# A change to a kernel

A Trainium2 kernel in Tile for eight cores. Each change is traced through the code before it is run; then its result is given, and at the end why.

## The inputs

From the reference program:

~~~python
kernel_name = 'mk_macaron_d1_jaxref_r8_f2414e'
~~~

The reference program's inputs, by name, type and shape, before any split over the cores:

~~~text
L0_attn_X: bfloat16 [1, 2048, 128]
L0_attn_Wq: bfloat16 [128, 1024]
L0_attn_bq: bfloat16 [1024]
L0_attn_Wk: bfloat16 [128, 1024]
L0_attn_Wv: bfloat16 [128, 1024]
L0_attn_Wproj: bfloat16 [1024, 128]
L0_attn_bproj: bfloat16 [128]
L0_attn_Wr: bfloat16 [128, 160]
L0_attn_br: bfloat16 [160]
L0_attn_b_nd: bfloat16 [10, 128]
L0_ffn_W_router: bfloat16 [128, 8]
L0_ffn_W_gate: bfloat16 [8, 128, 256]
L0_ffn_b_gate: bfloat16 [8, 256]
L0_ffn_W_up: bfloat16 [8, 128, 256]
L0_ffn_b_up: bfloat16 [8, 256]
L0_ffn_W_out: bfloat16 [8, 256, 128]
L0_ffn_b_out: bfloat16 [8, 128]
~~~

## The kernel

This version passes the check below.

~~~python
import contextlib
import numpy as np
import concourse.bass as bass
import concourse.tile as tile
from concourse import mybir
from concourse.libnrt import PhysicalAddress, get_dma_mask_from_physical, logical_to_physical_core_id
F32 = mybir.dt.float32
F16 = mybir.dt.float16
BF = mybir.dt.bfloat16
U32 = mybir.dt.uint32
AF = mybir.ActivationFunctionType
OP = mybir.AluOpType
AX = mybir.AxisListType
EPS = 1e-5
POOL_K = (6, 9, 12)
NEG = -60000.0
def input_shard_spec():
    return {"L0_attn_X": (None, ("core_a", "core_b", "hbm"), None)}
def route(arm, rank):
    phys = logical_to_physical_core_id(arm.logical - arm.logical % 8 + rank, arm.node_id_4)
    pa = PhysicalAddress.from_phys(phys, node_id=arm.node_id_4)
    return dict(pid=pa.pnc, routing_id=pa.rid, dma_engine_mask=get_dma_mask_from_physical(int(arm) % 128, phys))
def arrivals(arm, rank):
    phys = logical_to_physical_core_id(arm.logical - arm.logical % 8 + rank, arm.node_id_4)
    return get_dma_mask_from_physical(phys, int(arm) % 128).bit_count()
def kernel(tc, ins, outs):
    nc = tc.nc
    out = outs[0]
    V, S, G, PE, SP = nc.vector, nc.scalar, nc.gpsimd, nc.tensor, nc.sync
    flag_np = np.ones((8, 128), np.float32)
    flag_np[0] = 0.0
    flag_d = nc.inline_tensor(flag_np, name="flagc")
    c16 = np.zeros((128, 268), np.float16)
    c16[:, 0:128] = np.eye(128)
    c16[:, 128:136] = np.arange(8)[None]
    for j in range(2):
        for h in range(4):
            for n in range(10):
                c16[64 * j + 10 * h + n, 136 + h] = 1.0
                c16[n, 140 + 64 * j + 10 * h + n] = 1.0
    c16_d = nc.inline_tensor(c16, name="c16c")
    with (
        tc.sbuf_pool(name="const", bufs=1) as cp,
        tc.sbuf_pool(name="work", bufs=2) as wp,
        tc.psum_pool(name="ps", bufs=1) as pp,
        contextlib.ExitStack() as stack,
    ):
        stack.enter_context(tc.manual_schedule())
        def psA(shape, dt=F32):
            return pp.tile(shape, dt, name="psA", tag="a", bufs=4)
        def psB(shape, dt=F32):
            return pp.tile(shape, dt, name="psB", tag="b", bufs=2)
        def psC(shape, dt=F32):
            return pp.tile(shape, dt, name="psC", tag="c", bufs=1)
        psF = pp.tile([128, 512], F32, name="psF", tag="f", bufs=1)
        zer = cp.tile([128, 512], BF, name="zer")
        V.memset(zer[:], 0.0)
        def fill(n):
            for _ in range(n):
                PE.matmul(psF[:], lhsT=zer[:, 0:128], rhs=zer[:], start=True, stop=True)
        xin = cp.tile([128, 2, 128], BF, name="xin")
        wg = cp.tile([128, 8, 256], BF, name="wg")
        wu = cp.tile([128, 8, 256], BF, name="wu")
        wo = cp.tile([128, 8, 2, 128], BF, name="wo")
        Wg, Wu, Wo = ins["L0_ffn_W_gate"], ins["L0_ffn_W_up"], ins["L0_ffn_W_out"]
        cst = cp.tile([128, 268], F16, name="cst")
        ident = cst[:, 0:128]
        iota = cst[:, 128:136]
        raw1 = cp.tile([16, 256], BF, name="raw1")
        raw2 = cp.tile([10, 128], BF, name="raw2")
        wr = cp.tile([128, 8], BF, name="wr")
        bout = cp.tile([8, 128], BF, name="bout")
        bpr = cp.tile([1, 128], BF, name="bpr")
        bnd = cp.tile([10, 128], BF, name="bnd")
        wrp = cp.tile([128, 4, 64], BF, name="wrp")
        flag = cp.tile([128, 1], F32, name="flag")
        wq = cp.tile([128, 1024], BF, name="wq")
        wk = cp.tile([128, 1024], BF, name="wk")
        wv = cp.tile([128, 1024], BF, name="wv")
        wp_ = cp.tile([128, 8, 128], BF, name="wproj")
        S.dma_start(out=cst[:], in_=c16_d[:, :])
        SP.dma_start(out=xin[:], in_=ins["L0_attn_X"][0, :, :].rearrange("(b p) d -> p b d", p=128))
        S.preload_act_table_set("silu_and_others")
        S.dma_start(out=wg[:, 0:4, :], in_=Wg[0:4, :, :].rearrange("e d m -> d e m"))
        S.dma_start(out=wu[:, 0:4, :], in_=Wu[0:4, :, :].rearrange("e d m -> d e m"))
        G.dma_start(out=raw1[0:8, :], in_=ins["L0_ffn_b_gate"][:, :])
        G.dma_start(out=raw1[8:16, :], in_=ins["L0_ffn_b_up"][:, :])
        G.dma_start(out=wr[:], in_=ins["L0_ffn_W_router"][:, :])
        SP.dma_start(out=wg[:, 4:8, :], in_=Wg[4:8, :, :].rearrange("e d m -> d e m"))
        SP.dma_start(out=wu[:, 4:8, :], in_=Wu[4:8, :, :].rearrange("e d m -> d e m"))
        SP.dma_start(out=wo[:], in_=Wo[:, :, :].rearrange("e (p c) d -> p e c d", c=2))
        G.dma_start(out=bout[:], in_=ins["L0_ffn_b_out"][:, :])
        G.dma_start(out=raw2[0:8, :], in_=ins["L0_attn_bq"][:].rearrange("(c m) -> c m", m=128))
        G.memset(wrp[:], 0.0)
        epst = cp.tile([128, 1], F32, name="epst")
        mh = cp.tile([128, 3], F32, name="mh")
        V.memset(epst[:], EPS)
        V.memset(mh[:], -0.5)
        ident32 = cp.tile([128, 128], F32, name="ident32")
        V.tensor_copy(out=ident32[:], in_=ident)
        identb = cp.tile([16, 16], BF, name="identb")
        V.tensor_copy(out=identb[:], in_=ident[0:16, 0:16])
        ones = cp.tile([1, 128], BF, name="ones")
        V.memset(ones[:], 1.0)
        every = cp.tile([128, 8, 256], BF, name="every")
        xTh = cp.tile([128, 128], F16, name="xTh")
        Vx = cp.tile([128, 3, 16, 65], F16, name="Vx")
        V.memset(Vx[:, 1:3, :, 64:65], 1.0)
        NG = 4
        HG = 4
        ROW = 256 * HG
        RB = 128 * ROW
        E = [cp.tile([128, 2, 256, HG], F16, name=f"E{g}") for g in range(NG)]
        negt = cp.tile([128, 512], F16, name="negt")
        dsk = [nc.dram_tensor(f"dsk{g}", [2 * RB], F16) for g in range(NG)]
        bias = cp.tile([128, 2, 16], F32, name="bias")
        bq8 = cp.tile([128, 10], F32, name="bq8")
        brr = cp.tile([128, 2], F32, name="brr")
        wr32 = cp.tile([128, 8], F32, name="wr32")
        BD = cp.tile([128, 128, 4], BF, name="BD")
        def early_consts():
            ps = psC([128, 2, 16], BF)
            for c in range(2):
                PE.transpose(ps[:, c, :], raw1[:, c::2], identb[:])
            V.tensor_copy(out=bias[:], in_=ps[:])
        def late_loads():
            SP.dma_start(out=wrp[:, :, 0:40], in_=ins["L0_attn_Wr"][:, :].rearrange("e (g f) -> e g f", g=4))
            SP.dma_start(out=wk[:], in_=ins["L0_attn_Wk"][:, :])
            SP.dma_start(out=wq[:], in_=ins["L0_attn_Wq"][:, :])
            SP.dma_start(out=wv[:], in_=ins["L0_attn_Wv"][:, :])
            pid = SP.partition_id()
            SP.dma_start(out=flag[:], in_=flag_d[bass.ds(pid, 1), :].rearrange("r p -> (r p)").unsqueeze(1))
            SP.dma_start(out=wp_[:], in_=ins["L0_attn_Wproj"][:, :].rearrange("(c p) d -> p c d", p=128))
            G.memset(negt[:], NEG)
            G.dma_start(out=bnd[:], in_=ins["L0_attn_b_nd"][:, :])
            G.dma_start(out=raw3[:].rearrange("r (g f) -> r g f", g=2)[:, :, 0:40],
                        in_=ins["L0_attn_br"][:].rearrange("(r g f) -> r g f", r=2, g=2))
            G.dma_start(out=bpr[:], in_=ins["L0_attn_bproj"][:].unsqueeze(0))
            G.memset(every[:], 0.0)
            for g in range(NG):
                G.memset(E[g][:, :, 0, :], NEG)
                SP.dma_start(out=bass.AP(dsk[g], 512, [[ROW, 128], [RB, 2], [1, 512]]),
                             in_=negt[:].unsqueeze(1).to_broadcast([128, 2, 512]))
        raw3 = cp.tile([2, 128], BF, name="raw3")
        V.memset(raw3[:], 0.0)
        bndx = cp.tile([128, 128], F16, name="bndx")
        def late_consts():
            ps = psC([128, 10], BF)
            PE.transpose(ps[:, 0:8], raw2[0:8, :], identb[0:8, 0:8])
            PE.transpose(ps[:, 8:10], raw3[:], identb[0:2, 0:2])
            V.tensor_scalar(out=bq8[:, 0:8], in0=ps[:, 0:8], scalar1=0.125, scalar2=None, op0=OP.mult)
            V.tensor_copy(out=brr[:], in_=ps[:, 8:10])
            ps = psC([128, 128])
            PE.matmul(ps[:], lhsT=cst[0:10, 140:268], rhs=bnd[:], start=True, stop=True)
            S.activation(out=bndx[:], in_=ps[:], func=AF.Copy)
        def late_bd():
            for h in range(4):
                G.tensor_scalar(out=BD[:, :, h], in0=bndx[:, ::-1], scalar1=hm32[:, h:h + 1], scalar2=None, op0=OP.mult)
        hm32 = cp.tile([128, 4], F32, name="hm32")
        V.tensor_copy(out=hm32[:], in_=cst[:, 136:140])
        def ln_stats(xa, b, mv, nm):
            st = wp.tile([128, 6], F32, name="st" + nm, bufs=3)
            V.bn_stats(out=st[:], in_=xa[b])
            V.bn_aggr(out=mv[:, b, :], in_=st[:])
        def ln_rstd(mv, rs, b0, nb):
            V.tensor_scalar(out=rs[:, b0:b0 + nb], in0=mv[:, b0:b0 + nb, 1], scalar1=EPS, scalar2=None, op0=OP.add)
            G.tensor_tensor(out=rs[:, b0:b0 + nb], in0=rs[:, b0:b0 + nb], in1=mh[:, 0:nb], op=OP.pow)
        def ln_norm(xa, b, mv, rs, dst):
            V.tensor_scalar(out=dst, in0=xa[b], scalar1=mv[:, b, 0:1], scalar2=rs[:, b:b + 1],
                            op0=OP.subtract, op1=OP.mult)
        def router_mm(xT32, nb):
            pl = psC([128, nb, 8])
            for b in range(nb):
                PE.matmul(pl[:, b, :], lhsT=xT32[:, b, :], rhs=wr32[:], start=(b == 0), stop=(b == nb - 1))
            return pl
        def router_steps(pl, nb, nm, W, scale=1.0):
            lg = wp.tile([128, nb, 8], F32, name="lg" + nm)
            m8 = wp.tile([128, nb, 8], F32, name="m8" + nm)
            ix = wp.tile([128, nb, 8], U32, name="ix" + nm)
            df = wp.tile([128, nb, 9], F32, name="df" + nm)
            den = wp.tile([128, nb, 9], F32, name="den" + nm)
            ex = wp.tile([128, nb, 9], F32, name="ex" + nm)
            sm = wp.tile([128, nb, 1], F32, name="sm" + nm)
            w2 = wp.tile([128, nb, 2], F32, name="w2" + nm)
            ixf = wp.tile([128, nb, 2], F32, name="ixf" + nm)
            w = wp.tile([128, nb, 8], F32, name="w" + nm)
            wt = wp.tile([128, nb, 8], F32, name="wt" + nm)
            wh = wp.tile([128, nb, 8], F16, name="wh" + nm)
            def s0():
                V.tensor_copy(out=lg[:], in_=pl[:])
                for b in range(nb):
                    V.max(out=m8[:, b, :], in_=lg[:, b, :])
                for b in range(nb):
                    V.max_index(out=ix[:, b, :], in_max=m8[:, b, :], in_values=lg[:, b, :])
                G.tensor_tensor(out=df[:, :, 0:8], in0=lg[:], in1=m8[:, :, 0:1].to_broadcast([128, nb, 8]),
                                op=OP.subtract)
                G.tensor_tensor(out=df[:, :, 8:9], in0=m8[:, :, 1:2], in1=m8[:, :, 0:1], op=OP.subtract)
            def s1():
                S.activation(out=df[:], in_=df[:], func=AF.Tanh, scale=0.5)
                G.tensor_scalar(out=den[:], in0=df[:], scalar1=-1.0, scalar2=1.0, op0=OP.mult, op1=OP.add)
                G.tensor_scalar(out=ex[:], in0=df[:], scalar1=1.0, scalar2=None, op0=OP.add)
            def s2():
                V.reciprocal(out=den[:], in_=den[:])
                G.tensor_tensor(out=ex[:], in0=ex[:], in1=den[:], op=OP.mult)
                G.tensor_copy(out=ixf[:], in_=ix[:, :, 0:2])
            def s3():
                V.reduce_sum(out=sm[:], in_=ex[:, :, 0:8], axis=AX.X)
                G.tensor_scalar(out=sm[:], in0=sm[:], scalar1=1e-8, scalar2=1.0, op0=OP.mult, op1=OP.add)
                G.tensor_tensor(out=sm[:], in0=sm[:], in1=ex[:, :, 8:9], op=OP.add)
                for i, m in ((0, w), (1, wt)):
                    for b in range(nb):
                        G.tensor_scalar(out=m[:, b, :], in0=iota, scalar1=ixf[:, b, i:i + 1], scalar2=None,
                                        op0=OP.is_equal)
            def s4():
                V.reciprocal(out=w2[:, :, 0:1], in_=sm[:])
                if scale != 1.0:
                    V.tensor_scalar(out=w2[:, :, 0:1], in0=w2[:, :, 0:1], scalar1=scale, scalar2=None, op0=OP.mult)
                G.tensor_tensor(out=w2[:, :, 1:2], in0=ex[:, :, 8:9], in1=w2[:, :, 0:1], op=OP.mult)
                for i, m in ((0, w), (1, wt)):
                    G.tensor_tensor(out=m[:], in0=m[:], in1=w2[:, :, i:i + 1].to_broadcast([128, nb, 8]), op=OP.mult)
                G.tensor_tensor(out=w[:], in0=w[:], in1=wt[:], op=OP.add)
                G.tensor_copy(out=wh[:], in_=w[:])
            W["w"], W["wh"] = w, wh
            return [s0, s1, s2, s3, s4]
        def ffn_b(xa, nm, mv, rs, hook0):
            nb = 2
            xh = wp.tile([128, nb, 128], F32, name="xh" + nm, bufs=1)
            xT = cp.tile([128, nb, 128], F16, name="xT" + nm)
            xT32 = cp.tile([128, nb, 128], F32, name="xT32" + nm)
            pt = psA([128, 256])
            for b in range(nb):
                ln_norm(xa, b, mv, rs, xh[:, b, :])
                PE.transpose(pt[:, b * 128:b * 128 + 128], xh[:, b, :], ident32[:])
            V.tensor_copy(out=xT[:].rearrange("p b t -> p (b t)"), in_=pt[:])
            S.activation(out=xT32[:].rearrange("p b t -> p (b t)"), in_=pt[:], func=AF.Copy)
            hook0()
            ys = wp.tile([128, nb, 8, 128], F16, name="ys" + nm, bufs=1)
            hT = wp.tile([128, 16, 256], F16, name="hT" + nm, bufs=1)
            xTf = xT[:].rearrange("p b t -> p (b t)")
            W = {}
            def gu_mm(k):
                e, c = divmod(k, 2)
                pg = psA([128, 2, 256])
                PE.matmul(pg[:, 0, :], lhsT=wg[:, e, c::2], rhs=xTf, start=True, stop=False)
                PE.matmul(pg[:, 1, :], lhsT=wu[:, e, c::2], rhs=xTf, start=False, stop=True)
                return pg
            def gu_act(k, pg):
                e, c = divmod(k, 2)
                sl = wp.tile([128, 256], F16, name="sl" + nm, bufs=4)
                S.activation(out=sl[:], in_=pg[:, 0, :], func=AF.Silu, bias=bias[:, c, e:e + 1], scale=1.0)
                if k in POOL_K:
                    up = wp.tile([128, 256], F16, name="up" + nm, bufs=2)
                    S.activation(out=up[:], in_=pg[:, 1, :], func=AF.Identity, bias=bias[:, c, 8 + e:9 + e])
                    G.tensor_tensor(out=hT[:, k, :], in0=up[:], in1=sl[:], op=OP.mult)
                    return
                V.scalar_tensor_tensor(out=hT[:, k, :], in0=pg[:, 1, :], scalar=bias[:, c, 8 + e:9 + e], in1=sl[:],
                                       op0=OP.add, op1=OP.mult)
            def y_mm(b, half):
                py = psB([128, 4, 128])
                for e in range(4):
                    for c in range(2):
                        k = 2 * (4 * half + e) + c
                        PE.matmul(py[:, e, :], lhsT=hT[:, k, b * 128:b * 128 + 128], rhs=wo[:, 4 * half + e, c, :],
                                  start=(e == 0 and c == 0), stop=(c == 1 and e == 3))
                return py
            def y_act(b, half, py, es):
                for e in es:
                    S.activation(out=ys[:, b, 4 * half + e, :], in_=py[:, e, :], func=AF.Copy,
                                 scale=W["w"][:, b, 4 * half + e:4 * half + e + 1])
            def y_dve(b, half, py, e0):
                V.tensor_tensor(out=ys[:, b, 4 * half + e0:4 * half + 4, :], in0=py[:, e0:4, :],
                                in1=W["w"][:, b, 4 * half + e0:4 * half + 4].unsqueeze(2)
                                .to_broadcast([128, 4 - e0, 128]), op=OP.mult)
            def fin_a(b):
                pz = psA([128, 128])
                PE.matmul(pz[:], lhsT=W["wT"][:, b, :], rhs=bout[:], start=True, stop=False)
                for e in range(4):
                    PE.matmul(pz[:], lhsT=ident, rhs=ys[:, b, e, :], start=False, stop=False)
                return pz
            def fin_b(b, pz):
                for e in range(4, 8):
                    PE.matmul(pz[:], lhsT=ident, rhs=ys[:, b, e, :], start=False, stop=(e == 7))
            steps = []
            q = [gu_mm(0), gu_mm(1), gu_mm(2)]
            py = {}
            for k in range(16):
                if k + 3 < 16:
                    q.append(gu_mm(k + 3))
                if k == 0:
                    steps = router_steps(router_mm(xT32, nb), nb, nm, W)
                gu_act(k, q.pop(0))
                if 1 <= k <= 5:
                    steps[k - 1]()
                if k == 8:
                    py[1] = y_mm(1, 0)
                if k == 10:
                    py[0] = y_mm(0, 0)
                if k == 11:
                    y_dve(1, 0, py[1], 0)
                    pw = psC([8, nb, 128], F16)
                    for b in range(nb):
                        PE.transpose(pw[:, b, :], W["wh"][:, b, :], ident)
                if k == 13:
                    wT = wp.tile([8, nb, 128], F16, name="wT" + nm)
                    S.activation(out=wT[:], in_=pw[:], func=AF.Copy)
                    W["wT"] = wT
                    y_dve(0, 0, py[0], 2)
            y_act(0, 0, py[0], (0, 1))
            p1 = fin_a(1)
            py1 = y_mm(1, 1)
            p0 = fin_a(0)
            py0 = y_mm(0, 1)
            for b, p in ((1, py1), (0, py0)):
                y_act(b, 1, p, (0, 1))
                y_dve(b, 1, p, 2)
            fin_b(1, p1)
            fin_b(0, p0)
            return p0, p1
        def ffn_a(xa, nm, mv, rs, hook0, mid):
            nb = 2
            xh = wp.tile([128, nb, 128], F32, name="xh" + nm, bufs=1)
            xT = cp.tile([128, nb, 128], F16, name="xT" + nm)
            xL = cp.tile([128, nb, 128], F16, name="xL" + nm)
            xT32 = cp.tile([128, nb, 128], F32, name="xT32" + nm)
            pt = psA([128, 256])
            for b in range(nb):
                ln_norm(xa, b, mv, rs, xh[:, b, :])
                PE.transpose(pt[:, b * 128:b * 128 + 128], xh[:, b, :], ident32[:])
            xTf, xLf, x32f = [t[:].rearrange("p b t -> p (b t)") for t in (xT, xL, xT32)]
            V.tensor_copy(out=xTf, in_=pt[:])
            S.activation(out=x32f, in_=pt[:], func=AF.Copy)
            V.tensor_tensor(out=xLf, in0=x32f, in1=xTf, op=OP.subtract)
            hook0()
            hT = wp.tile([128, 16, 256], F16, name="hT" + nm, bufs=1)
            hL = wp.tile([128, 16, 256], F16, name="hL" + nm, bufs=1)
            W = {}
            def gu_mm(k):
                e, c = divmod(k, 2)
                pg = psA([128, 2, 256])
                for i, x in ((0, xTf), (1, xLf)):
                    PE.matmul(pg[:, 0, :], lhsT=wg[:, e, c::2], rhs=x, start=(i == 0), stop=False)
                    PE.matmul(pg[:, 1, :], lhsT=wu[:, e, c::2], rhs=x, start=False, stop=(i == 1))
                return pg
            def gu_act(k, pg):
                e, c = divmod(k, 2)
                sl = wp.tile([128, 256], F32, name="sl" + nm, bufs=3)
                h32 = wp.tile([128, 256], F32, name="h32" + nm, bufs=3)
                S.activation(out=sl[:], in_=pg[:, 0, :], func=AF.Silu, bias=bias[:, c, e:e + 1], scale=1.0)
                V.scalar_tensor_tensor(out=h32[:], in0=pg[:, 1, :], scalar=bias[:, c, 8 + e:9 + e], in1=sl[:],
                                       op0=OP.add, op1=OP.mult)
                return h32
            def h_split(k, h32):
                S.activation(out=hT[:, k, :], in_=h32[:], func=AF.Copy)
                G.tensor_tensor(out=hL[:, k, :], in0=h32[:], in1=hT[:, k, :], op=OP.subtract)
            def y_mm(b, e0, n, py):
                for e in range(e0, e0 + n):
                    for i, h in ((0, hT), (1, hL)):
                        for c in range(2):
                            PE.matmul(py[:, e - e0, :], lhsT=h[:, 2 * e + c, b * 128:b * 128 + 128],
                                      rhs=wo[:, e, c, :], start=(e == e0 and i + c == 0),
                                      stop=(e == e0 + n - 1 and i + c == 2))
            acc = [None, None]
            def y_acc(b, e, src):
                t = wp.tile([128, 128], F32, name=f"acc{b}" + nm, bufs=2)
                V.scalar_tensor_tensor(out=t[:], in0=src, scalar=W["w"][:, b, e:e + 1],
                                       in1=xa[b] if acc[b] is None else acc[b], op0=OP.mult, op1=OP.add)
                acc[b] = t[:]
            q = [gu_mm(0), gu_mm(1), gu_mm(2)]
            hs = {}
            for k in range(16):
                if k + 3 < 16:
                    q.append(gu_mm(k + 3))
                if k == 0:
                    steps = router_steps(router_mm(xT32, nb), nb, nm, W, 0.5)
                hs[k] = gu_act(k, q.pop(0))
                if k >= 1:
                    h_split(k - 1, hs.pop(k - 1))
                if 1 <= k <= 5:
                    steps[k - 1]()
                if k in (6, 7):
                    mid[k - 6]()
                if k == 9:
                    pw = psC([8, nb, 128], F16)
                    for b in range(nb):
                        PE.transpose(pw[:, b, :], W["wh"][:, b, :], ident)
                    wT = wp.tile([8, nb, 128], F16, name="wT" + nm)
                    S.activation(out=wT[:], in_=pw[:], func=AF.Copy)
                if k == 10:
                    pz = psC([128, nb, 128])
                    for b in range(nb):
                        PE.matmul(pz[:, b, :], lhsT=wT[:, b, :], rhs=bout[:], start=(b == 0), stop=(b == 1))
                    for b in range(nb):
                        t = wp.tile([128, 128], F32, name=f"acc{b}" + nm, bufs=2)
                        V.tensor_tensor(out=t[:], in0=pz[:, b, :], in1=xa[b], op=OP.add)
                        acc[b] = t[:]
                if k >= 7 and k % 2 == 1:
                    e = (k - 7) // 2
                    py = psB([128, nb, 128])
                    for b in range(nb):
                        for i, h in ((0, hT), (1, hL)):
                            for c in range(2):
                                PE.matmul(py[:, b, :], lhsT=h[:, 2 * e + c, b * 128:b * 128 + 128], rhs=wo[:, e, c, :],
                                          start=(b + i + c == 0), stop=(b + i + c == 3))
                    hs["py", e] = py
                if k >= 10 and k % 2 == 0:
                    e = (k - 10) // 2
                    py = hs.pop(("py", e))
                    for b in (1, 0):
                        y_acc(b, e, py[:, b, :])
            h_split(15, hs.pop(15))
            for e in range(5, 8):
                py = psB([128, nb, 128])
                for b in (1, 0):
                    for i, h in ((0, hT), (1, hL)):
                        for c in range(2):
                            PE.matmul(py[:, b, :], lhsT=h[:, 2 * e + c, b * 128:b * 128 + 128], rhs=wo[:, e, c, :],
                                      start=(b == 1 and i + c == 0), stop=(b == 0 and i + c == 2))
                hs["py", e] = py
            for e in range(3, 8):
                py = hs.pop(("py", e))
                for b in (1, 0):
                    y_acc(b, e, py[:, b, :])
            return acc
        fill(14)
        mv1 = wp.tile([128, 2, 2], F32, name="mv1")
        rs1 = wp.tile([128, 2], F32, name="rs1")
        for b in range(2):
            ln_stats([xin[:, 0, :], xin[:, 1, :]], b, mv1, "1")
        ln_rstd(mv1, rs1, 0, 2)
        def hook0():
            early_consts()
            V.tensor_copy(out=wr32[:], in_=wr[:])
            late_loads()
            cc_box.append(stack.enter_context(
                tc.collective(replica_groups=[list(range(8))], shared_outs=[xTh[:], every[:]], sems=2)
            ))
        mva = wp.tile([128, 2, 2], F32, name="mva")
        rsa = wp.tile([128, 2], F32, name="rsa")
        xha = wp.tile([128, 2, 128], F16, name="xha", bufs=1)
        xTa = cp.tile([128, 2, 128], F16, name="xTa")
        cc_box = []
        x1b = ffn_a([xin[:, b, :] for b in range(2)], "1", mv1, rs1, hook0, (late_consts, late_bd))
        cc = cc_box[0]
        S.preload_act_table_set("exp_and_others")
        pta = psC([128, 2, 128], F16)
        def flip(b):
            PE.transpose(pta[:, b, :], xha[:, b, :], ident)
        ln_stats(x1b, 1, mva, "a")
        ln_rstd(mva, rsa, 1, 1)
        ln_norm(x1b, 1, mva, rsa, xha[:, 1, :])
        ln_stats(x1b, 0, mva, "a")
        ln_rstd(mva, rsa, 0, 1)
        fill(5)
        flip(1)
        V.tensor_copy(out=xTa[:, 1, :], in_=pta[:, 1, :])
        for arm in tc.SwitchCoreId([mybir.EngineType.Pool]):
            r = arm.logical % 8
            cc.remote_dma(xTh[:], xTa[:, 1, :], remote_sem=cc.sems[0], **route(arm, (r + 1) % 8))
            cc.wait_inc(cc.sems[0], arrivals(arm, (r + 7) % 8), acquire=[xTh[:]])
        ln_norm(x1b, 0, mva, rsa, xha[:, 0, :])
        fill(3)
        flip(0)
        V.tensor_copy(out=xTa[:, 0, :], in_=pta[:, 0, :])
        xTo = xTa[:].rearrange("p b t -> p (b t)")
        RT = cp.tile([128, 2, 256], F16, name="RT")
        for j in range(2):
            pr = psA([128, 256])
            PE.matmul(pr[:], lhsT=wrp[:, 2 * j:2 * j + 2, :].rearrange("p g f -> p (g f)"), rhs=xTo,
                      start=True, stop=True)
            if j == 0:
                V.tensor_scalar(out=RT[:, j, :], in0=pr[:], scalar1=brr[:, j:j + 1], scalar2=None, op0=OP.add)
            else:
                S.activation(out=RT[:, j, :], in_=pr[:], func=AF.Identity, bias=brr[:, j:j + 1])
        Gs = [cp.tile([128, 2, 512], F16, name=f"Gs{g}") for g in range(NG)]
        QT = cp.tile([128, 8, 256], F16, name="QT")
        KT = cp.tile([128, 8, 256], F16, name="KT")
        KH = cp.tile([128, 8, 128], F16, name="KH")
        def g_part(g):
            j, gg = divmod(g, 2)
            for b in range(2):
                pgx = psB([128, 512]) if b else psA([128, 512])
                PE.matmul(pgx[:], lhsT=RT[64 * gg:64 * gg + 40, j, b * 128:b * 128 + 128],
                          rhs=BD[64 * gg:64 * gg + 40, :, :].rearrange("p d h -> p (d h)"), start=True, stop=True)
                if b == 0:
                    S.activation(out=Gs[g][:, b, :], in_=pgx[:], func=AF.Copy)
                else:
                    V.tensor_copy(out=Gs[g][:, b, :], in_=pgx[:])
            SP.dma_start(out=bass.AP(dsk[g], 0, [[ROW, 128], [RB, 2], [1, 512]]), in_=Gs[g][:])
        def q_part(c):
            pq = psA([128, 2, 256])
            for i in range(2):
                PE.matmul(pq[:, i, :], lhsT=wq[:, (c + i) * 128:(c + i) * 128 + 128], rhs=xTo, start=(i == 0),
                          stop=(i == 1))
            for i in range(2):
                S.activation(out=QT[:, c + i, :], in_=pq[:, i, :], func=AF.Identity, bias=bq8[:, c + i:c + i + 1],
                             scale=0.125)
        def k_part(c):
            pk = psB([128, 2, 256])
            for i in range(2):
                PE.matmul(pk[:, i, :], lhsT=wk[:, (c + i) * 128:(c + i) * 128 + 128], rhs=xTo, start=(i == 0),
                          stop=(i == 1))
            V.tensor_copy(out=KT[:, c:c + 2, :], in_=pk[:])
        def kh_part(c):
            pk = psA([128, 4, 128])
            for i in range(4):
                PE.matmul(pk[:, i, :], lhsT=wk[:, (c + i) * 128:(c + i) * 128 + 128], rhs=xTh[:], start=(i == 0),
                          stop=(i == 3))
            V.tensor_copy(out=KH[:, c:c + 4, :], in_=pk[:])
        def v_part(kb, hh, on_act):
            pv = psB([128, 512])
            xk = xTh[:] if kb == 0 else xTa[:, kb - 1, :]
            PE.matmul(pv[:], lhsT=xk, rhs=wv[:, hh * 512:hh * 512 + 512], start=True, stop=True)
            dst = Vx[:, kb, hh * 8:hh * 8 + 8, 0:64]
            src = pv[:].rearrange("p (h d) -> p h d", h=8)
            if kb == 0:
                S.activation(out=dst, in_=src, func=AF.Copy, scale=flag[:, 0:1])
            elif on_act:
                S.activation(out=dst, in_=src, func=AF.Copy)
            else:
                V.tensor_copy(out=dst, in_=src)
        for g in range(4):
            g_part(g)
        for g in range(4):
            SP.dma_start(out=E[g][:, :, 1:256, :].rearrange("p b j h -> p b (j h)"),
                         in_=bass.AP(dsk[g], 0, [[ROW - HG, 128], [RB, 2], [1, 255 * HG]]))
        G.tensor_copy(out=Vx[:, 0, :, 64:65], in_=flag[:, 0:1].unsqueeze(1).to_broadcast([128, 16, 1]))
        q_part(0)
        k_part(0)
        q_part(2)
        k_part(2)
        kh_part(0)
        v_part(1, 0, True)
        v_part(2, 0, False)
        v_part(0, 0, True)
        q_part(4)
        k_part(4)
        q_part(6)
        k_part(6)
        fill(4)
        An = cp.tile([128, 2, 16, 64], F16, name="An")
        AT = cp.tile([128, 8, 256], F16, name="AT")
        PIECES = [(0, 0), (1, 0), (1, 1), (2, 1)]
        WT = {}
        def logits(c):
            pls = []
            for s in range(2):
                pl = psA([128, 512])
                r = slice(64 * s, 64 * s + 64)
                for kb, q0, nq, col in ((1, 0, 256, 128), (2, 128, 128, 384), (0, 0, 128, 0)):
                    kt = KH[r, c, :] if kb == 0 else KT[r, c, (kb - 1) * 128:kb * 128]
                    PE.matmul(pl[:, col:col + nq], lhsT=kt, rhs=QT[r, c, q0:q0 + nq], start=(kb == 1), stop=False)
                pls.append(pl)
            for s in range(2):
                h = 2 * c + s
                g, hl = divmod(h, HG)
                pl = pls[s]
                for i, (kb, q) in enumerate(PIECES):
                    off = 128 * (kb - q)
                    PE.matmul(pl[:, i * 128:i * 128 + 128], lhsT=E[g][:, q, off:off + 128, hl], rhs=ident,
                              start=False, stop=(i == 3))
                wt = wp.tile([128, 512], BF, name="wt", bufs=6)
                S.activation(out=wt[:], in_=pl[:], func=AF.Exp)
                WT[h] = wt
        def av(c):
            pa = psB([128, 2, 2, 65])
            for s in range(2):
                h = 2 * c + s
                for q in range(2):
                    for i2 in range(2):
                        i = 2 * q + i2
                        kb = PIECES[i][0]
                        PE.matmul(pa[:, q, s, :], lhsT=WT[h][:, i * 128:i * 128 + 128], rhs=Vx[:, kb, h, :],
                                  start=(s == 0 and i == 0), stop=(s == 1 and i == 3))
            rc = wp.tile([128, 2, 2, 1], F32, name="rc")
            V.reciprocal(out=rc[:], in_=pa[:, :, :, 64:65])
            V.tensor_tensor(out=An[:, :, 2 * c:2 * c + 2, :], in0=pa[:, :, :, 0:64],
                            in1=rc[:].to_broadcast([128, 2, 2, 64]), op=OP.mult)
        def at(c):
            pt = psC([128, 256], F16)
            for q in range(2):
                PE.transpose(pt[:, q * 128:q * 128 + 128], An[:, q, 2 * c:2 * c + 2, :].rearrange("p h d -> p (h d)"),
                             ident)
            V.tensor_copy(out=AT[:, c, :], in_=pt[:])
        rest = [lambda: kh_part(4), lambda: v_part(2, 1, False), lambda: v_part(1, 1, False), lambda: v_part(0, 1, True)]
        for c in range(8):
            logits(c)
            if c < 4:
                rest[c]()
            if c >= 1:
                av(c - 1)
            if c >= 2:
                at(c - 2)
        S.preload_act_table_set("silu_and_others")
        av(7)
        at(6)
        x2 = cp.tile([128, 2, 128], F32, name="x2")
        mv2 = wp.tile([128, 2, 2], F32, name="mv2")
        rs2 = wp.tile([128, 2], F32, name="rs2")
        pos = []
        perm = ident32[:].rearrange("p (a q) -> p q a", q=2)
        for q in range(2):
            po = psA([128, 128])
            PE.matmul(po[:], lhsT=ones[:], rhs=bpr[:], start=True, stop=False)
            for b in range(2):
                PE.matmul(po[64 * b:64 * b + 64, :], lhsT=perm[:, q, :], rhs=x1b[b], start=False, stop=False)
            for c in range(7):
                PE.matmul(po[:], lhsT=AT[:, c, q::2], rhs=wp_[:, c, :], start=False, stop=False)
            pos.append(po)
        at(7)
        for q in range(2):
            po = pos[q]
            PE.matmul(po[:], lhsT=AT[:, 7, q::2], rhs=wp_[:, 7, :], start=False, stop=True)
            st = wp.tile([128, 6], F32, name="st2", bufs=3)
            V.bn_stats(out=st[:], in_=po[:])
            V.bn_aggr(out=mv2[:, q, :], in_=st[:])
        ln_rstd(mv2, rs2, 0, 2)
        fill(6)
        def keep_x2():
            for q in range(2):
                S.activation(out=x2[:, q, :], in_=pos[q][:], func=AF.Copy)
        pz = ffn_b([p[:] for p in pos], "2", mv2, rs2, keep_x2)
        x3 = cp.tile([128, 2, 128], BF, name="x3")
        for b in (1, 0):
            V.scalar_tensor_tensor(out=x3[:, b, :], in0=pz[b][:], scalar=0.5, in1=x2[:, b, :], op0=OP.mult, op1=OP.add)
        for arm in tc.SwitchCoreId([mybir.EngineType.Pool]):
            r = arm.logical % 8
            cc.remote_dma(every[:, r, :], x3[:].rearrange("p b d -> p (b d)"), remote_sem=cc.sems[1], **route(arm, 0))
            if r == 0:
                tot = sum(arrivals(arm, k) for k in range(8))
                cc.wait_inc(cc.sems[1], tot, acquire=[every[:]])
        SP.dma_start(out=out[0, :, :].rearrange("(r p b) d -> p r (b d)", b=2, p=128), in_=every[:])
~~~

## The check

Each version is built for the chip and then run in the instruction-level simulator with its race detector on. The run must end, and the outputs must be finite and agree with the reference within bounds. A version can fail by a data race, a semaphore race, a deadlock, NaN or inf, wrong values, a read of memory that it has not written, or a refusal by the build. The simulator fills memory that was never written with NaN and refuses most reads of bytes that still belong to an earlier tile. Tile gives a tile its slot at its first write; tiles of one tag take their slots in the order in which the code first writes them, while other ready work may be reordered; a deadlock over slots is found when the kernel is built.

## Change 1, to the kernel above

~~~diff
--- before.py
+++ after.py
@@ -110,7 +110,8 @@
         HG = 4
         ROW = 256 * HG
         RB = 128 * ROW
-        E = [cp.tile([128, 2, 256, HG], F16, name=f"E{g}") for g in range(NG)]
+        Eall = cp.tile([128, NG, 2, 256, HG], F16, name="Eall")
+        E = [Eall[:, g] for g in range(NG)]
         negt = cp.tile([128, 512], F16, name="negt")
         dsk = [nc.dram_tensor(f"dsk{g}", [2 * RB], F16) for g in range(NG)]
         bias = cp.tile([128, 2, 16], F32, name="bias")
@@ -539,6 +540,14 @@
         fill(4)
         An = cp.tile([128, 2, 16, 64], F16, name="An")
         AT = cp.tile([128, 8, 256], F16, name="AT")
+        rcall = cp.tile([128, 8, 2, 2], F32, name="rcall")
+        rcf = rcall[:].rearrange("p c q s -> p (c q s)")
+        okt = cp.tile([128, 32], BF, name="okt")
+        onec = cp.tile([128, 1], BF, name="onec")
+        G.memset(onec[:], 1.0)
+        big = cp.tile([1, 128], BF, name="big")
+        G.memset(big[:], 65536.0)
+        good = cp.tile([1, 1], mybir.dt.int32, name="good")
         PIECES = [(0, 0), (1, 0), (1, 1), (2, 1)]
         WT = {}
         def logits(c):
@@ -571,16 +580,71 @@
                         kb = PIECES[i][0]
                         PE.matmul(pa[:, q, s, :], lhsT=WT[h][:, i * 128:i * 128 + 128], rhs=Vx[:, kb, h, :],
                                   start=(s == 0 and i == 0), stop=(s == 1 and i == 3))
-            rc = wp.tile([128, 2, 2, 1], F32, name="rc")
-            V.reciprocal(out=rc[:], in_=pa[:, :, :, 64:65])
+            V.reciprocal(out=rcall[:, c, :, :].unsqueeze(3), in_=pa[:, :, :, 64:65])
+            if c == 7:
+                row_check()
             V.tensor_tensor(out=An[:, :, 2 * c:2 * c + 2, :], in0=pa[:, :, :, 0:64],
-                            in1=rc[:].to_broadcast([128, 2, 2, 64]), op=OP.mult)
+                            in1=rcall[:, c, :, :].unsqueeze(3).to_broadcast([128, 2, 2, 64]), op=OP.mult)
+        def row_check():
+            V.tensor_scalar(out=okt[:], in0=rcf, scalar1=1e-18, scalar2=None, op0=OP.is_ge)
+            V.scalar_tensor_tensor(out=okt[:], in0=rcf, scalar=1e18, in1=okt[:], op0=OP.is_le, op1=OP.mult)
+            pn = psF[0:1, 0:32]
+            PE.matmul(pn, lhsT=onec[:], rhs=okt[:], start=True, stop=True)
+            V.tensor_reduce(out=good[:], in_=pn, axis=AX.X, op=OP.min)
         def at(c):
             pt = psC([128, 256], F16)
             for q in range(2):
                 PE.transpose(pt[:, q * 128:q * 128 + 128], An[:, q, 2 * c:2 * c + 2, :].rearrange("p h d -> p (h d)"),
                              ident)
             V.tensor_copy(out=AT[:, c, :], in_=pt[:])
+        def exact_softmax():
+            hrow = wp.tile([1, 128], BF, name="hrow")
+            V.tensor_scalar(out=hrow[:], in0=big[:], scalar1=flag[0:1, 0:1], scalar2=-65536.0, op0=OP.mult, op1=OP.add)
+            with tc.For_i(0, 4, 1) as g:
+                for par in range(2):
+                    c = g * 2 + par
+                    qc = wp.tile([128, 256], F16, name="qc")
+                    kc = wp.tile([128, 384], F16, name="kc")
+                    V.tensor_copy(out=qc[:], in_=QT[:, bass.ds(c, 1), :].rearrange("p o t -> p (o t)"))
+                    V.tensor_copy(out=kc[:, 0:128], in_=KH[:, bass.ds(c, 1), :].rearrange("p o t -> p (o t)"))
+                    V.tensor_copy(out=kc[:, 128:384], in_=KT[:, bass.ds(c, 1), :].rearrange("p o t -> p (o t)"))
+                    pa = psB([128, 2, 2, 65])
+                    for s in range(2):
+                        pl = psA([128, 2, 256])
+                        r = slice(64 * s, 64 * s + 64)
+                        for q in range(2):
+                            PE.matmul(pl[:, q, :], lhsT=qc[r, 128 * q:128 * q + 128],
+                                      rhs=kc[r, 128 * q:128 * q + 256], start=(q == 0), stop=False)
+                        PE.matmul(pl[:, 0, 0:128], lhsT=ones[:], rhs=hrow[:], start=False, stop=False)
+                        for q in range(2):
+                            PE.matmul(pl[:, q, :], lhsT=ident,
+                                      rhs=Eall[:, bass.ds(g, 1), q, :, 2 * par + s].rearrange("p o j -> p (o j)"),
+                                      start=False, stop=(q == 1))
+                        mx = wp.tile([128, 2], F32, name="mx")
+                        V.reduce_max(out=mx[:], in_=pl[:], axis=AX.X)
+                        V.tensor_scalar(out=mx[:], in0=mx[:], scalar1=-1.0, scalar2=None, op0=OP.mult)
+                        pe = wp.tile([128, 2, 256], F16, name="pe")
+                        for q in range(2):
+                            S.activation(out=pe[:, q, :], in_=pl[:, q, :], func=AF.Exp, bias=mx[:, q:q + 1])
+                        ptw = psC([128, 4, 128], F16)
+                        for i in range(4):
+                            PE.transpose(ptw[:, i, :], pe[:, i // 2, (i % 2) * 128:(i % 2) * 128 + 128], ident)
+                        wt = wp.tile([128, 4, 128], F16, name="wtx")
+                        V.tensor_copy(out=wt[:], in_=ptw[:])
+                        for i in range(4):
+                            PE.matmul(pa[:, i // 2, s, :], lhsT=wt[:, i, :],
+                                      rhs=Vx[:, PIECES[i][0], bass.ds(c * 2 + s, 1), :].rearrange("p o d -> p (o d)"),
+                                      start=(s == 0 and i == 0), stop=(s == 1 and i == 3))
+                    rcx = wp.tile([128, 2, 2, 1], F32, name="rcx")
+                    V.reciprocal(out=rcx[:], in_=pa[:, :, :, 64:65])
+                    anx = wp.tile([128, 2, 128], F16, name="anx")
+                    V.tensor_tensor(out=anx[:].rearrange("p q (s d) -> p q s d", s=2), in0=pa[:, :, :, 0:64],
+                                    in1=rcx[:].to_broadcast([128, 2, 2, 64]), op=OP.mult)
+                    pt = psC([128, 256], F16)
+                    for q in range(2):
+                        PE.transpose(pt[:, q * 128:q * 128 + 128], anx[:, q, :], ident)
+                    V.tensor_copy(out=AT[:, bass.ds(c, 1), :].rearrange("p o t -> p (o t)"), in_=pt[:])
+            proj(range(8))
         rest = [lambda: kh_part(4), lambda: v_part(2, 1, False), lambda: v_part(1, 1, False), lambda: v_part(0, 1, True)]
         for c in range(8):
             logits(c)
@@ -596,20 +660,25 @@
         x2 = cp.tile([128, 2, 128], F32, name="x2")
         mv2 = wp.tile([128, 2, 2], F32, name="mv2")
         rs2 = wp.tile([128, 2], F32, name="rs2")
-        pos = []
         perm = ident32[:].rearrange("p (a q) -> p q a", q=2)
-        for q in range(2):
-            po = psA([128, 128])
-            PE.matmul(po[:], lhsT=ones[:], rhs=bpr[:], start=True, stop=False)
-            for b in range(2):
-                PE.matmul(po[64 * b:64 * b + 64, :], lhsT=perm[:, q, :], rhs=x1b[b], start=False, stop=False)
-            for c in range(7):
-                PE.matmul(po[:], lhsT=AT[:, c, q::2], rhs=wp_[:, c, :], start=False, stop=False)
-            pos.append(po)
+        pos = [psA([128, 128]) for q in range(2)]
+        def proj(cs):
+            for q in range(2):
+                po = pos[q]
+                for c in cs:
+                    if c == 0:
+                        PE.matmul(po[:], lhsT=ones[:], rhs=bpr[:], start=True, stop=False)
+                        for b in range(2):
+                            PE.matmul(po[64 * b:64 * b + 64, :], lhsT=perm[:, q, :], rhs=x1b[b], start=False, stop=False)
+                    PE.matmul(po[:], lhsT=AT[:, c, q::2], rhs=wp_[:, c, :], start=False, stop=(c == 7))
+        proj(range(7))
         at(7)
+        proj([7])
+        ngood = nc.values_load(good[0:1, 0:1], min_val=0, max_val=128)
+        with tc.If(ngood < 128, preferred_fallthrough_block=False):
+            exact_softmax()
         for q in range(2):
             po = pos[q]
-            PE.matmul(po[:], lhsT=AT[:, 7, q::2], rhs=wp_[:, 7, :], start=False, stop=True)
             st = wp.tile([128, 6], F32, name="st2", bufs=3)
             V.bn_stats(out=st[:], in_=po[:])
             V.bn_aggr(out=mv2[:, q, :], in_=st[:])
~~~

### Trace

1. The hunks, in order.
 - E: four tiles become views `Eall[:, g]` of one tile [128, 4, 2, 256, 4] F16.
 - New const tiles: `rcall`, `okt`, `onec`, `big`, `good`.
 - `av`: the reciprocal goes into `rcall[:, c]`; at c = 7 `row_check()` runs before the multiply.
 - `row_check`: two VectorE compares, a matmul into `psF[0:1, 0:32]`, and a min into int32 `good`.
 - `exact_softmax`: a runtime loop over g using tags a, b and c and new work tiles, ending in `proj(range(8))`.
 - Projection: moved into `proj`; then `values_load` and `tc.If(ngood < 128)`; the last c = 7 matmul moves ahead of the branch.

2. E views. One `E{g}` took 2·256·4·2 = 4096 bytes per partition, and `Eall` takes 16384, so the sum is unchanged. `E[g][:, :, 0, :]` is a [128, 2, 4] view for the memset. `E[g][:, :, 1:256, :]` is [128, 2, 255, 4] with b step 1024, j step 4 and h step 1, so `(j h)` merges to 1020 elements, matching `255 * HG`. The logits read `E[g][:, q, off:off + 128, hl]` keeps its indices. Column j = 0 comes from the GpSimd memset and 1..255 from the DMA, so every byte has a writer before the reads. A coarser dependency over one tile could only add waits in program order, and no read precedes a write that it needs. Closed.

3. Space. The added const tiles are under 1 KiB per partition. The work tiles at two buffers are qc 1024, kc 1536, pe 2048, wtx 2048, anx 1024 and hrow 512 bytes, with small ones beside, near 8.5 KiB. Large existing tiles (weights about 20 KiB, E 16, Gs 8, the hT and hL tiles 24, QT/KT/KH 10, An/AT 8, Vx 6, every 4, ys 4) come to roughly 100 KiB, against about 208 usable. Growth is small.

4. `rcall`. In `av(c)`, `rcall[:, c, :, :].unsqueeze(3)` is [128, 2, 2, 1], the shape of `pa[:, :, :, 64:65]`, in q, s order. Trips c = 0, 3 and 7 write bytes 0..15, 48..63 and 112..127 of 128. Does `row_check` read a column that nobody wrote? It runs inside `av(7)`, after the eighth reciprocal, and `av(0..6)` have been issued by then. `def row_check` stands before the loop that calls `av`, so the name resolves. The read-after-write on VectorE is same-engine; the Trainium skill's VectorE page says the drain alone does not make that safe, but Tile tracks these tiles and emits the wait.

5. `row_check` operands. `okt` bf16 holds 0 or 1; the second instruction reads it in place elementwise at the same addresses. The matmul has lhsT [128, 1] and rhs [128, 32], both bf16, giving out [1, 32] in fp32. `onec` was written by `G.memset(onec[:], 1.0)`. The count per column is at most 128, exact. The reduction reads PSUM on VectorE, legal, along the free axis, and writes int32 to SBUF. A minimum is not a sum, so an accumulation-precision refusal has no evident cause; 128.0 converts exactly.

6. psF. Could the count meet `fill`? `fill(4)` writes the bank before on TensorE; the matmul has `start=True`, so it overwrites its columns. `fill(6)` comes after the branch and must wait for the reduction's read under Tile's tracking. There is no live accumulation in that bank. Ordered.

7. Does the branch run? `ngood` is 128 if every reciprocal lies in [1e-18, 1e18]. Each query row sees at least its own key, as j = 0..255 minus the NEG cells leaves it; on rank 0 the flag zeroes block 0 but kb = q + 1 remains. The passing base exponentiates unshifted and gives correct bf16 weights, so ordinary sums sit far inside the range. `min_val=0, max_val=128` covers the count. The branch is expected to be skipped on all eight cores, but it must still build.

8. Projection on the skipped path. `proj(range(7))` writes pos[0] then pos[1], the same start, x1b and c = 0..6 order as before. `stop` appears at c == 7 in `proj([7])`, after `at(7)`. The bn_stats reads now follow the branch. Both c = 7 matmuls precede both bn_stats. Values unchanged.

9. Slots inside the branch. Tag a has 4 banks; the two pos tiles stay live, as bn_stats, ln_norm and `keep_x2` read them later. Each `pl` lives within one s, so four per loop trip pass through the other two banks. Would reuse demand a pos slot? Slots come from a free pool, and all logits tiles of tag a are finished, since exp read them before `av(7)`. Tag b: one `pa` per par, two slots. Tag c: ptw, ptw, pt per par, each read out by a VectorE copy before the next first write; ptw is 1024 bytes. No cycle shows. `hrow` and the rest are written inside before being read.

10. Shapes in the branch. For g = 0, par = 0: c = 0, and `kc[r, 0:256]` is key blocks 0 and 1 while q = 1 takes blocks 1 and 2. `Eall[:, ds(g,1), q, :, 2*par+s]` is [128, 1, 256], h = 4g + 2par + s, right for g = 3, par = 1, s = 1: 15. With `ident` stationary the output is query by key, matching qcᵀ·kc. Does `"p o j -> p (o j)"` merge when o steps 2048 and j spans 1024? The o dim has size 1, so its step is immaterial, though the printed lines do not show how the builder tests it. The matmul free size is 256, PSUM fits in one bank, and `bass.ds` is already used in the kernel with a register.

11. State after the branch. The Exp inside needs another activation table than the preloaded silu set; the Trainium skill's ScalarE page says a load is placed before every activation that needs one, per block. The loop's semaphore resets sit behind full barriers. `cc.sems[1]` is not waited on in the branch, and core 0's `every` is not written in the branch. The waits of the collective are unchanged.

12. Weighing. No fault is established. The riskiest new accesses are the `good` load into every engine's register and the merged strided view of `Eall`; the first is closed by `V.tensor_reduce(out=good[:], ...)` issued in `av(7)` before `values_load`, the second rests on a size-1 dim. The forecast is that the skipped branch leaves the output as before, with a residual chance of refusal by the build.

Verdict before the run: it passes the check (chance of passing: 75 in 100).

### Result

The version deadlocked.

~~~text
concourse.bass_interp.DeadlockException: Deadlock detected!
Tile psA_2106 (needed by I-2088, BassTileLoopBlock from kernel.py::603) is waiting for a slot of tag 'a' of pool 'ps' (bufs=4); only 2 of that tag's slots are held (by psA_2043, psA_2044), but this control-flow block can't start until as many are free as its body uses.
If the tiles on a line above must be live at the same time, raise bufs= for their tag or give some of them another tag.
Core 0, ins I-2220, InstMatmult from kernel.py::670 deadlocked waiting for instruction I-2088, BassTileLoopBlock from kernel.py::603 to start in instruction I-2220
Core 0, ins I-2221, InstMatmult from kernel.py::672 deadlocked waiting for instruction I-2220, InstMatmult from kernel.py::670 to start in instruction I-2221
Core 0, ins I-2222, InstMatmult from kernel.py::672 deadlocked waiting for instruction I-2220, InstMatmult from kernel.py::670 to start in instruction I-2222
Core 0, ins I-2222, InstMatmult from kernel.py::672 deadlocked waiting for instruction I-2221, InstMatmult from kernel.py::672 to start in instruction I-2222
Core 0, ins I-2223, InstMatmult from kernel.py::673 deadlocked waiting for instruction I-2159, InstTensorCopy from kernel.py::646 to complete in instruction I-2223
Core 0, ins I-2223, InstMatmult from kernel.py::673 deadlocked waiting for instruction I-2222, InstMatmult from kernel.py::672 to start in instruction I-2223
Core 0, ins I-2223, InstMatmult from kernel.py::673 deadlocked waiting for instruction I-2220, InstMatmult from kernel.py::670 to start in instruction I-2223
Core 0, ins I-2223, InstMatmult from kernel.py::673 deadlocked waiting for instruction I-2221, InstMatmult from kernel.py::672 to start in instruction I-2223
Core 0, ins I-2224, InstMatmult from kernel.py::673 deadlocked waiting for instruction I-2219, InstTensorCopy from kernel.py::646 to complete in instruction I-2224
[cut]
~~~

## Trying a fix

The message says that the loop block I-2088 cannot start: psA_2106 needs tag 'a' (bufs=4), where psA_2043 and psA_2044 hold two slots. These are likely the two tiles of `pos`, written by `proj(range(7))` and read again after the branch. In the loop body, `pl = psA([128, 2, 256])` stands inside both `par` and `s`, so one trip makes 2·2 = 4 tiles, likely taking all four slots, and only two are free. This loop block needs its slots free before it starts, and `pos` cannot be released until after the branch. That placement of `pl` set it off. A repair can bring the body down to at most two slots. All eight PSUM banks are allotted, so raising `bufs` is no cure; one `pl` per trip, rewritten after its readers, needs one slot. The list is cut after I-2224.

~~~diff
--- before.py
+++ after.py
@@ -602,4 +602,5 @@
             V.tensor_scalar(out=hrow[:], in0=big[:], scalar1=flag[0:1, 0:1], scalar2=-65536.0, op0=OP.mult, op1=OP.add)
             with tc.For_i(0, 4, 1) as g:
+                pl = psA([128, 2, 256])
                 for par in range(2):
                     c = g * 2 + par
@@ -611,5 +612,4 @@
                     pa = psB([128, 2, 2, 65])
                     for s in range(2):
-                        pl = psA([128, 2, 256])
                         r = slice(64 * s, 64 * s + 64)
                         for q in range(2):
~~~

One tag 'a' tile in the body fits beside the two `pos` tiles. Each next `start=True` matmul waits for the maximum and both Exp reads of the previous logits, so the values remain. Tag 'b' still needs both its slots and tag 'c' its only one, but their earlier tiles have all been read out before the loop. The risk is a second fault in the branch, such as a dynamic-slice refusal, that the deadlock hid; no line shows one. Chance of passing: 77 in 100.

The patched version passed the check.

The run confirms that one `pl` per trip lets the loop block start beside the two live `pos` tiles; the patched version was not run on a chip. The patch cures the fault and keeps the whole change. It gives up overlap: each `s` rewrites the logits bank only after the previous reads of it. Two tiles, with `pl` created once per `par`, would by the count also fit. The branch is expected to be skipped, so the pass does not vouch for its values.

## Why change 1 failed

The rule that decides the case comes from the message: here, this control-flow block can't start until as many slots of tag 'a' are free as its body uses. It applies when the block is scheduled at build time, so it does not matter that the branch would be skipped at run time. Before change 1, no control-flow block stood between the writes of `pos` and their readers, so tiles of tag "a" could rotate through the other slots.

On a chip. The build stops while the instructions are being ordered, so no program exists and nothing reaches a chip.

The trace in hindsight. Step 9 is the false one. It let the `pl` tiles rotate as they would in straight-line code: "Slots come from a free pool". It assumed without checking that the loop can start with only two slots of the tag free. Rotation inside a body is not itself the fault: the patched version still creates four `mx`, four `pe` and four `wtx` tiles per body from a pool with `bufs=2`.

The printed code gave both numbers: four `psA` calls in the unrolled body, and two `pos` tiles live on both sides of `with tc.If(...)`, against `bufs=4` in `psA`. 4 + 2 exceeds 4. Step 9's "No cycle shows" followed from the wrong model.

Its dismissal of tags "b" and "c" holds. The patched version keeps two `pa` tiles against `bufs=2`, and four `ptw` and two `pt` tiles against `bufs=1`, and it passes: no tile of either tag stays live across the block. Step 12 then ranked the `good` load and the `Eall` view as riskiest and left the slot claim out.

To carry over. When a change adds a control-flow block, such as a `For_i` loop, whose body creates tiles of a tag that also has tiles live across the block, in SBUF or PSUM, add the body's tiles, with Python loops unrolled and counted up to `bufs` at most, to those live tiles. Where the block itself does not use those live tiles, as the loop here does not use `pos`, the sum must fit `bufs`, even if a runtime branch would skip the block.
